# A change to a kernel

A Trainium2 kernel in raw Bass. Each change is traced through the code before it is run; then its result is given, and at the end why.

## The inputs

From the reference program:

~~~python
kernel_name = 'mk_decoder_postln_d2_seqx_r4_151b4e'
~~~

The reference program's inputs, by name, type and shape:

~~~text
x: float32 [16, 128, 512]
ctx_2048: float32 [16, 128, 512]
L0_attn_wq_down: float32 [512, 192]
L0_attn_q_norm_w: float32 [192]
L0_attn_wq_up: float32 [192, 2048]
L0_attn_wq_rope: float32 [192, 1024]
L0_attn_wkv_down: float32 [512, 128]
L0_attn_kv_norm_w: float32 [128]
L0_attn_wkv_up: float32 [128, 4096]
L0_attn_wk_rope: float32 [512, 64]
L0_attn_wo: float32 [2048, 512]
L0_xattn_W_q: float32 [128, 512]
L0_xattn_W_kv: float32 [128, 1024]
L0_xattn_W_out: float32 [512, 128]
L0_xattn_b_out: float32 [128]
L0_ffn_in_gamma: float32 [512]
L0_ffn_in_beta: float32 [512]
L0_ffn_agg_w: float32 [512, 512]
L0_ffn_agg_b: float32 [512]
L0_ffn_pn_gamma: float32 [512]
L0_ffn_pn_beta: float32 [512]
L0_ffn_d1_w: float32 [512, 2048]
L0_ffn_d1_b: float32 [2048]
L0_ffn_d2_w: float32 [2048, 512]
L0_ffn_d2_b: float32 [512]
L0_ffn_bc_w: float32 [512, 512]
L0_ffn_bc_b: float32 [512]
L0_ffn_gate_w: float32 [512, 512]
L0_ffn_gate_b: float32 [512]
L0_ffn_out_gamma: float32 [512]
L0_ffn_out_beta: float32 [512]
L1_attn_Wq: float32 [512, 512]
L1_attn_bq: float32 [512]
L1_attn_Wk: float32 [512, 512]
L1_attn_bk: float32 [512]
L1_attn_Wv: float32 [512, 512]
L1_attn_bv: float32 [512]
L1_attn_Wo: float32 [512, 512]
L1_attn_bo: float32 [512]
L1_xattn_w: float32 [512]
L1_xattn_u: float32 [512]
L1_ffn_w1: float32 [2048, 512]
L1_ffn_w2: float32 [512, 2048]
~~~

## The kernel

This version passes the check below. Parts that the changes do not touch are left out, as marked.

~~~python
from contextlib import ExitStack
import concourse.bass as bass
from concourse import mybir
F32 = mybir.dt.float32
F32R = mybir.dt.float32r
BF16 = mybir.dt.bfloat16
ACT = mybir.ActivationFunctionType
ALU = mybir.AluOpType
X = mybir.AxisListType.X
B, T, D = 16, 128, 512
NC = D // 128
H0, QR, KVR, DN, DR = 16, 192, 128, 128, 64
# ... lines 13 to 17 left out
    def __init__(self, ctx, nc, name, uses, shared=None):
# ... lines 19 to 22 left out
        self.before = {}
# ... lines 24 to 27 left out
        self.after = {u: self.before[u] + parts for u, parts in uses}
# ... lines 29 to 35 left out
class Steps:
    def __init__(self, ctx, nc, name, steps):
        self.sem = ctx.enter_context(nc.semaphore(name))
        self.steps = steps.split()
        self.n = len(self.steps)
        self.given = 0
    def did(self, step):
        assert self.steps[self.given % self.n] == step, (step, self.steps[self.given % self.n])
        self.given += 1
        return self.sem, 1
    def at(self, b, step):
        return b * self.n + self.steps.index(step) + 1
# ... lines 48 to 50 left out
def wait_apart(eng, sem, value, tick):
    eng.wait_ge(sem, value)
    eng.sem_inc(tick, 1)
def reciprocal_deviation(pool, moments, at, steps, b, var, rstd, power, eps, tick, one="eps", two="rstd"):
    wait_apart(pool, moments, at, tick)
# ... lines 56 to 58 left out
def layer0_attention(nc, dram):
    with ExitStack() as ctx:
        def sb(name, shape, dt=F32):
            return ctx.enter_context(nc.sbuf_tensor(name, shape, dt))
        def sem(name):
            return ctx.enter_context(nc.semaphore(name))
# ... lines 65 to 182 left out
        at = Bank(ctx, nc, "at", [("x", 1), ("c", 4), ("p0", 1), ("p1", 1), ("p2", 1), ("p3", 1), ("k0", 1), ("k1", 1)])
# ... lines 184 to 195 left out
        rms_ready = Steps(ctx, nc, "rms_steps", "eps rstd")
# ... lines 197 to 202 left out
        n1_rstd = Steps(ctx, nc, "norm1_rstd_steps", "eps rstd")
# ... lines 204 to 215 left out
        n2_rstd = Steps(ctx, nc, "norm2_rstd_steps", "eps rstd")
# ... lines 217 to 557 left out
        def _(dve):
            for bank in banks:
                dve.engine_nop().then_inc(bank.drained, START)
            def attn(b, s):
# ... lines 562 to 596 left out
                if s - 2 in SC:
                    g = SC.index(s - 2)
                    dve.wait_ge(a_exp, b * 4 + g + 1)
                    dve.reciprocal(ainv[:, g, :], asum[:, g, :]).then_inc(a_inv, 1)
# ... lines 601 to 620 left out
            def inverse(b, t):
                bank = xs[t % 2]
                dve.wait_ge(bank.drained, bank.read(b, f"s{t}"))
                dve.reciprocal(xinv[:, t % 4:t % 4 + 1], xsum[:, t % 4:t % 4 + 1]).then_inc(x_inv, 1)
# ... lines 625 to 753 left out
def thought(nc, dram, W, ident, identb, tick, tick2, second_in):
    with ExitStack() as ctx:
        def sb(name, shape, dt=F32):
            return ctx.enter_context(nc.sbuf_tensor(name, shape, dt))
# ... lines 758 to 785 left out
        with ExitStack() as c:
            act_s = Steps(c, nc, "first_scalar", "tT")
            dve_s = Steps(c, nc, "first_vector", "stats moments normed scaled t th")
            pool_s = Steps(c, nc, "first_gpsimd", "power ones eps rstd")
            pe_s = Steps(c, nc, "first_tensor", "t agg")
# ... lines 791 to 805 left out
            def _(pool):
                pool.memset(power[:], -0.5).then_inc(*pool_s.did("power"))
                pool.memset(ones[:], 1.0).then_inc(*pool_s.did("ones"))
                pool.wait_ge(dve_s.sem, dve_s.at(0, "moments"))
# ... lines 810 to 813 left out
            def _(dve):
                dve.wait_ge(weights_in, 64)
                dve.bn_stats(st[:, 0:6], th[:]).then_inc(*dve_s.did("stats"))
                dve.wait_ge(dve_s.sem, dve_s.at(0, "stats"))
                dve.bn_aggr(st[:, 6:8], st[:, 0:6]).then_inc(*dve_s.did("moments"))
# ... lines 819 to 843 left out
        with ExitStack() as c:
            act_s = Steps(c, nc, "steps_scalar", "g0 g1 w1b g2 w2b g3")
            dve_s = Steps(c, nc, "steps_vector", "stats moments normed scaled t biased "
                          "sum1 mean1 inv1 a10 a11 a12 a13 shift1 diag1 sum2 mean2 inv2 a2 shift2 diag2")
            pool_s = Steps(c, nc, "steps_gpsimd", "eps rstd")
# ... lines 849 to 871 left out
            def _(pool):
                with pool.Fori(0, K_STEPS) as k:
                    reciprocal_deviation(pool, dve_s.sem, dve_s.at(k, "moments"), pool_s, k, st[:, 7:8], rs[:],
                                         power[:], 1e-6, tick)
            @block.vector
            def _(dve):
# ... lines 878 to 887 left out
                with dve.Fori(0, K_STEPS) as k:
                    dve.wait_ge(dy.drained, k * 1 + START)
                    dve.bn_stats(st[:, 0:6], th[:]).then_inc(*dve_s.did("stats"))
                    wait_apart(dve, dve_s.sem, dve_s.at(k, "stats"), tick2)
                    dve.bn_aggr(st[:, 6:8], st[:, 0:6]).then_inc(*dve_s.did("moments"))
# ... lines 893 to 906 left out
                    dve.reciprocal(winv[:], wscale[:]).then_inc(*dve_s.did("inv1"))
                    dve.wait_ge(dve_s.sem, dve_s.at(k, "inv1"))
# ... lines 909 to 925 left out
                    dve.reciprocal(winv[:, 0:1], wscale[:, 0:1]).then_inc(*dve_s.did("inv2"))
# ... lines 927 to 1033 left out
        with ExitStack() as c:
            steps = Steps(c, nc, "last_steps", "turned tT bc summed halved")
# ... lines 1036 to 1061 left out
                dve.wait_ge(steps.sem, steps.at(0, "bc"))
                dve.tensor_tensor(t[:], ps[0:B, :], small["bcb"][:], ALU.add).then_inc(*order["summed"])
                dve.wait_ge(steps.sem, steps.at(0, "summed"))
                dve.tensor_scalar(t[:], t[:], 0.5, None, ALU.mult).then_inc(*order["halved"])
H1, D1 = 16, 32
def second_layer(nc, dram, W, ident, identb, tick, tick2, second_in):
    with ExitStack() as ctx:
        def sb(name, shape, dt=F32):
            return ctx.enter_context(nc.sbuf_tensor(name, shape, dt))
        def sem(name):
            return ctx.enter_context(nc.semaphore(name))
        gate, wq, wk, wv = (W[n] for n in ("gate", "wq1", "wk1", "wv1"))
        wo = sb("wo1", [128, NC, D])
        rows = {n: sb(n, [128, D]) for n in ("gb", "og", "ob", "bo")}
        cols = {n: sb(n, [128, 4]) for n in ("bq", "bk", "bv", "wu", "ww")}
        causal = sb("causal2", [128, 128])
        power = sb("power2", [128, 1])
        wreset = sb("wreset", [128, NC, T])
        reset = sb("reset", [128, NC, T])
        x2 = sb("x2t", [128, D])
        hb = sb("hbt", [128, D])
        xT = sb("xTt", [128, NC, 128])
        tg = sb("tg", [128, D])
        r3 = sb("r3", [128, D])
        st = sb("st3", [128, 8])
        rs = sb("rs3", [128, 1])
        st4 = sb("st4", [128, 8])
        rs4 = sb("rs4", [128, 1])
        x3b = sb("x3b", [128, D])
        r4 = sb("r4", [128, D])
        x3T = sb("x3Tt", [128, NC, 128])
        qT = sb("qT1", [128, 4, 128])
        kT = sb("kT1", [128, 4, 128])
        v = sb("v1", [128, D])
        p = sb("p1", [128, 4, D])
        pT = sb("pT1", [128, 4, D])
        pmax = sb("pmax", [128, 4, 4])
        psum = sb("psum", [128, 4, 4])
        pinv = sb("pinv", [128, 4, 4])
        oT = sb("oT1", [128, 4, 128])
        x4 = sb("x4", [128, D])
        x4r = sb("x4r", [128, D])
        cx = sb("cx", [128, D])
        kk = sb("kk", [128, D])
        vv = sb("vv", [128, D])
        uk = sb("uk", [128, D])
        on = sb("on", [128, D + 1])
        pn = sb("pn", [128, D + 1])
        qn = sb("qn", [128, D + 1])
        ob_ = sb("obefore", [128, D])
        no = sb("no", [128, D])
        ae = sb("ae", [128, 2, D])
        a2 = sb("a2e2", [128, 2, D])
        r5 = sb("r5", [128, D])
        x5 = sb("x5", [128, D])
        st5 = sb("st5", [128, 8])
        rs5 = sb("rs5", [128, 1])
        sc = sb("sc", [128, 8])
        tq = sb("tq", [128, D])
        hmax = sb("hmax", [128, 4])
        xq = sb("xq", [128, D], BF16)
        xqT = sb("xqT", [128, NC, 128], BF16)
        h = sb("h1", [128, HID])
        hq = sb("hq", [128, HID], BF16)
        hqT = sb("hqT", [128, NH, 128], BF16)
        e = Bank(ctx, nc, "e", [("x2T", 1), ("gate", 1)])
        f = [Bank(ctx, nc, "f0", [("x3T", 1), ("s0", 1), ("p0", 1), ("o", 1), ("y", 1)]),
             Bank(ctx, nc, "f1", [("q", 1), ("s1", 1), ("p1", 1)]),
             Bank(ctx, nc, "f2", [("k", 1), ("s2", 1), ("p2", 1)]),
             Bank(ctx, nc, "f3", [("v", 1), ("s3", 1), ("p3", 1)])]
        kv = Bank(ctx, nc, "kv", [("kT", 1), ("vT", 1)])
        g = [Bank(ctx, nc, "g0", [("wkv", 1), ("h0", 1), ("h2", 1), ("t0", 1), ("t2", 1), ("y", 1)]),
             Bank(ctx, nc, "g1", [("xq", 1), ("h1", 1), ("h3", 1), ("t1", 1), ("t3", 1)])]
        weights_in = sem("second_weights_loaded")
        wo_in = sem("output_matrix_loaded")
        set_up = sem("recurrence_tables_made")
        x2_in, hb_in, cx_in, stored = sem("x2_loaded"), sem("half_broadcast_loaded"), sem("ctx2_loaded"), sem("out_stored")
# ... lines 1139 to 1145 stand in the diff
        A3 = Steps(ctx, nc, "stage3_scalar", "x4r expo expn")
        P3 = Steps(ctx, nc, "stage3_gpsimd", "uk before wo ev")
        D4 = Steps(ctx, nc, "stage4_vector", "stats moments x5 amax clip inv127 s127 m127 round bound "
                   "hm0 hm1 hm2 hm3 hmax hclip hinv hs127 hm127 hround0 hbound0 hround1 hbound1 scaled stats6 moments6 out")
        A4 = Steps(ctx, nc, "stage4_scalar", "xq g0 g1 g2 g3 hq0 hq1")
        P4 = Steps(ctx, nc, "stage4_gpsimd", "eps rstd eps6 rstd6")
        SLOTS = 9
        def pipeline(eng, stages):
            def iteration(i):
                for s in range(SLOTS):
                    for lead, stage in stages:
                        if not isinstance(i, int) or 0 <= i + lead < B:
                            stage(i + lead, s)
            for i in range(-4, 0):
                iteration(i)
            with eng.Fori(0, B - 4) as i:
                iteration(i)
            for i in range(B - 4, B):
                iteration(i)
        def first(b):
            return isinstance(b, int) and b == 0
        block = ctx.enter_context(nc.Block())
        def row(name, b):
            return dram[name][bass.ds(b, 1)].rearrange("o p n -> (o p) n") if not isinstance(b, int) else dram[name][b]
        @block.sync
        def _(sp):
            sp.dma_start(x2[:], dram["x2"][0]).then_inc(x2_in, 16)
            sp.dma_start(wo[:], dram["wo1"]).then_inc(wo_in, 16)
            sp.dma_start(hb[:], dram["hb"][0:1, :].to_broadcast([128, D])).then_inc(hb_in, 16)
            sp.dma_start(cx[:], dram["ctx"][0]).then_inc(cx_in, 16)
            for n, tile in rows.items():
                sp.dma_start(tile[:], dram[n].to_broadcast([128, D])).then_inc(weights_in, 16)
            for n, tile in cols.items():
                sp.dma_start(tile[:], dram[n]).then_inc(weights_in, 16)
            def next_x2(b, s):
                if s == 1 and not (isinstance(b, int) and b == B - 1):
                    sp.wait_ge(D1_.sem, D1_.at(b, "x2sum"))
                    sp.wait_ge(x2_in, b * 16 + 16)
                    sp.dma_start(x2[:], row("x2", b + 1)).then_inc(x2_in, 16)
                    sp.wait_ge(hb_in, b * 16 + 16)
                    sp.dma_start(hb[:], dram["hb"][bass.ds(b + 1, 1), :].to_broadcast([128, D])).then_inc(hb_in, 16)
            def next_ctx(b, s):
                if s == 1 and not (isinstance(b, int) and b == B - 1):
                    sp.wait_ge(kv.filled, kv.full(b, "vT"))
                    sp.wait_ge(cx_in, b * 16 + 16)
                    sp.dma_start(cx[:], row("ctx", b + 1)).then_inc(cx_in, 16)
            def store(b, s):
                if s == 8:
                    sp.wait_ge(D4.sem, D4.at(b, "out"))
                    sp.dma_start(row("out", b), r5[:]).then_inc(stored, 16)
            pipeline(sp, ((0, store), (1, next_ctx), (3, next_x2)))
            sp.wait_ge(stored, B * 16 + START)
        @block.tensor
        def _(pe):
            def turn(bank, use, b, src, to=None):
                pe.wait_ge(bank.drained, bank.empty(b, use))
                half = src.dtype == BF16
                dst = bank.t[:].bitcast(BF16) if half else bank.t[:]
                for c in range(4):
                    mm = pe.transpose(dst[:, c * 128:(c + 1) * 128], src[:, c * 128:(c + 1) * 128],
                                      identb[:] if half else ident[:])
                mm.then_inc(bank.filled, 1)
            def stage1(b, s):
                if s == 5:
                    pe.wait_ge(x2_in, b * 16 + 16)
                    turn(e, "x2T", b, x2[:])
                if s == 6:
                    pe.wait_ge(e.drained, e.read(b, "x2T"))
                    for c in range(NC):
                        mm = pe.matmul(e.t[:], xT[:, c, :], gate[:, c, :], start=(c == 0), stop=(c == NC - 1))
                    mm.then_inc(e.filled, 1)
            def stage2a(b, s):
                if s == 4:
                    pe.wait_ge(D1_.sem, D1_.at(b, "x3"))
                    turn(f[0], "x3T", b, r3[:])
                if s == 5:
                    pe.wait_ge(f[0].drained, f[0].read(b, "x3T"))
# ... lines 1223 to 1242 left out
            def stage2b(b, s):
# ... lines 1244 to 1262 left out
            def stage3(b, s):
                if s == 0:
                    pe.wait_ge(D2.sem, D2.at(b, "x4"))
                    turn(kv, "kT", b, x4[:])
# ... lines 1267 to 1269 left out
            def stage4(b, s):
# ... lines 1271 to 1276 left out
                if s in (3, 4):
                    if s == 3:
                        pe.wait_ge(g[1].drained, g[1].read(b, "xq"))
                    for n in (2 * s - 6, 2 * s - 5):
                        bank = g[n % 2]
                        pe.wait_ge(bank.drained, bank.empty(b, f"h{n}"))
                        for c in range(NC):
                            mm = pe.matmul(bank.t[:], xqT[:, c, :], W["w1q"][:, c, n * D:(n + 1) * D],
                                           start=(c == 0), stop=(c == NC - 1))
                        mm.then_inc(bank.filled, 1)
                if s == 6:
                    for n in range(4):
                        pe.wait_ge(A4.sem, A4.at(b, f"hq{n // 2}"))
                        turn(g[n % 2], f"t{n}", b, hq[:, n * D:(n + 1) * D])
                if s == 7:
                    pe.wait_ge(g[1].drained, g[1].read(b, "t3"))
                    pe.wait_ge(g[0].drained, g[0].empty(b, "y"))
                    for c in range(NH):
                        mm = pe.matmul(g[0].t[:], hqT[:, c, :], W["w2q"][:, c, :], start=(c == 0), stop=(c == NH - 1))
                    mm.then_inc(g[0].filled, 1)
            pe.wait_ge(second_in, 4 * 16)
            pipeline(pe, ((1, stage3), (2, stage2b), (3, stage2a), (4, stage1), (0, stage4)))
        @block.scalar
        def _(act):
            def drain(bank, use, b, out, **kw):
                act.wait_ge(bank.filled, bank.full(b, use))
                src = bank.t[:].bitcast(BF16)[:, 0:D] if out.dtype == BF16 else bank.t[:]
                act.activation(out, src, ACT.Copy, **kw).then_inc(bank.drained, 1)
            def flat(t):
                return t.rearrange("p c m -> p (c m)")
            def stage1(b, s):
                if s == 5:
                    drain(e, "x2T", b, flat(xT[:]))
                if s == 6:
                    act.wait_ge(e.drained, e.read(b, "gate"))
                    act.activation(tg[:], tg[:], ACT.Tanh, scale=0.5).then_inc(*A1.did("tanh"))
            def stage2a(b, s):
                if s == 4:
                    drain(f[0], "x3T", b, flat(x3T[:]))
                if s == 5:
                    drain(f[3], "v", b, v[:])
                if s == 7:
                    for j in range(4):
                        act.wait_ge(D2.sem, D2.at(b, f"max{j}"))
                        for m in range(4):
                            tile = p[:, j, m * 128:(m + 1) * 128]
                            ex = act.activation(tile, tile, ACT.Exp, bias=pmax[:, j, m:m + 1], accum_out=psum[:, j, m:m + 1])
                        ex.then_inc(*A2.did(f"exp{j}"))
            def stage2b(b, s):
                if s in (0, 1):
                    for j in (2 * s, 2 * s + 1):
                        drain(f[j], f"p{j}", b, pT[:, j, :])
            def stage3(b, s):
                if s == 0:
                    drain(kv, "kT", b, kk[:])
                if s == 1:
                    if not first(b):
                        act.wait_ge(g[0].drained, g[0].read(b - 1, "wkv"))
                    act.activation(x4r[:], x4[:], ACT.Copy).then_inc(*A3.did("x4r"))
                if s == 2:
                    act.wait_ge(D3.sem, D3.at(b, "e"))
                    act.activation(ae[:], ae[:], ACT.Exp).then_inc(*A3.did("expo"))
                    act.wait_ge(D3.sem, D3.at(b, "e2"))
                    act.activation(a2[:], a2[:], ACT.Exp).then_inc(*A3.did("expn"))
            def stage4(b, s):
                if s == 2:
                    act.wait_ge(D4.sem, D4.at(b, "bound"))
                    act.activation(xq[:], tq[:], ACT.Copy, bias=-MAGIC).then_inc(*A4.did("xq"))
                    drain(g[1], "xq", b, flat(xqT[:]))
                if s == 4:
                    for n in range(4):
                        act.wait_ge(g[n % 2].drained, g[n % 2].read(b, f"h{n}"))
                        act.activation(h[:, n * D:(n + 1) * D], h[:, n * D:(n + 1) * D], ACT.Gelu_apprx_tanh)\
                            .then_inc(*A4.did(f"g{n}"))
                if s == 6:
                    for n in range(2):
                        act.wait_ge(D4.sem, D4.at(b, f"hbound{n}"))
                        act.activation(hq[:, n * HID // 2:(n + 1) * HID // 2], h[:, n * HID // 2:(n + 1) * HID // 2], ACT.Copy,
                                       bias=-MAGIC).then_inc(*A4.did(f"hq{n}"))
                    for n in (0, 2):
                        drain(g[0], f"t{n}", b, flat(hqT[:, 4 * n:4 * n + 4, :]))
            pipeline(act, ((0, stage4), (1, stage3), (2, stage2b), (3, stage2a), (4, stage1)))
        @block.gpsimd
        def _(pool):
            cst = Steps(ctx, nc, "constants_gpsimd", "power causal reset w z mask r resets")
            pool.memset(power[:], -0.5).then_inc(*cst.did("power"))
            pool.memset(causal[:], 0.0).then_inc(*cst.did("causal"))
            pool.memset(reset[:], 0.0).then_inc(*cst.did("reset"))
            pool.memset(on[:, 0:1], 0.0).then_inc(*cst.did("w"))
            pool.memset(pn[:, 0:1], 0.0)
            pool.memset(qn[:, 0:1], 0.0).then_inc(*cst.did("z"))
            pool.wait_ge(cst.sem, cst.at(0, "z"))
            pool.affine_select(out=causal[:], in_=causal[:], compare_op=ALU.is_ge, fill=MASKED, base=0,
                               pattern=[[-1, 128]], channel_multiplier=1).then_inc(*cst.did("mask"))
            pool.memset(reset[:, :, 0:1], NEVER).then_inc(*cst.did("r"))
            pool.wait_ge(weights_in, 9 * 16)
            pool.wait_ge(cst.sem, cst.at(0, "r"))
            pool.tensor_tensor(wreset[:], reset[:], cols["ww"][:].rearrange("p (c o) -> p c o", o=1)
                               .to_broadcast([128, NC, T]), ALU.add).then_inc(*cst.did("resets"))
            pool.wait_ge(cst.sem, cst.at(0, "resets"))
            pool.sem_inc(set_up, 1)
            def stage1(b, s):
                if s == 7:
                    reciprocal_deviation(pool, D1_.sem, D1_.at(b, "moments"), P1, b, st[:, 7:8], rs[:], power[:], 1e-6,
                                         tick, "epsf", "rstdf")
                if s == 8:
                    pool.wait_ge(D1_.sem, D1_.at(b, "normed"))
                    pool.tensor_tensor(r3[:], r3[:], rows["og"][:], ALU.mult).then_inc(*P1.did("og"))
                    pool.wait_ge(P1.sem, P1.at(b, "og"))
                    pool.tensor_tensor(r3[:], r3[:], rows["ob"][:], ALU.add).then_inc(*P1.did("ob"))
            def stage1b(b, s):
                if s == 1:
                    reciprocal_deviation(pool, D1_.sem, D1_.at(b, "moments3"), P1, b, st[:, 7:8], rs[:], power[:], 1e-5,
                                         tick, "eps3", "rstd3")
            def stage2a(b, s):
                if s == 4:
                    pool.wait_ge(D1_.sem, D1_.at(b, "x3"))
# ... lines 1394 to 1402 stand in the diff
                        op.then_inc(*P2.did(f"norm{j}"))
            def stage2b(b, s):
                if s == 2:
                    reciprocal_deviation(pool, D2.sem, D2.at(b, "moments"), P2, b, st4[:, 7:8], rs4[:], power[:], 1e-5,
                                         tick)
            def stage3(b, s):
                if s == 0:
                    pool.wait_ge(kv.drained, kv.read(b, "kT"))
                    pool.tensor_tensor(uk[:].rearrange("p (c t) -> p c t", c=NC), kk[:].rearrange("p (c t) -> p c t", c=NC),
                                       cols["wu"][:].rearrange("p (c o) -> p c o", o=1).to_broadcast([128, NC, T]),
                                       ALU.add).then_inc(*P3.did("uk"))
                if s == 1:
                    pool.wait_ge(D3.sem, D3.at(b, "on"))
                    pool.tensor_tensor(ob_[:], on[:, 0:D], reset[:].rearrange("p c t -> p (c t)"), ALU.add)\
                        .then_inc(*P3.did("before"))
                    pool.wait_ge(P3.sem, P3.at(b, "before"))
                    pool.tensor_tensor(a2[:, 0, :].rearrange("p (c t) -> p c t", c=NC),
                                       ob_[:].rearrange("p (c t) -> p c t", c=NC),
                                       cols["ww"][:].rearrange("p (c o) -> p c o", o=1).to_broadcast([128, NC, T]),
                                       ALU.add).then_inc(*P3.did("wo"))
                if s == 3:
                    pool.wait_ge(A3.sem, A3.at(b, "expo"))
                    pool.tensor_tensor(uk[:], ae[:, 1, :], vv[:], ALU.mult).then_inc(*P3.did("ev"))
            def stage4(b, s):
                if s == 0:
                    reciprocal_deviation(pool, D4.sem, D4.at(b, "moments"), P4, b, st5[:, 7:8], rs5[:], power[:], 1e-5,
                                         tick, "eps", "rstd")
                if s == 7:
                    reciprocal_deviation(pool, D4.sem, D4.at(b, "moments6"), P4, b, st5[:, 7:8], rs5[:], power[:], 1e-5,
                                         tick, "eps6", "rstd6")
            pipeline(pool, ((0, stage4), (1, stage3), (2, stage2b), (3, stage1b), (3, stage2a), (4, stage1)))
        @block.vector
        def _(dve):
            for bank in [e, *f, kv, *g]:
                dve.engine_nop().then_inc(bank.drained, START)
            dve.engine_nop().then_inc(stored, START)
            dve.wait_ge(weights_in, 9 * 16)
            dve.wait_ge(set_up, 1)
            def wide(ap):
                return ap.rearrange("p (c t) -> p c t", c=4)
            def each(ap):
                return ap.rearrange("p (c o) -> p c o", o=1).to_broadcast([128, 4, 128])
            def moments(steps, b, tile, stats, one, two):
                dve.bn_stats(stats[:, 0:6], tile).then_inc(*steps.did(one))
                wait_apart(dve, steps.sem, steps.at(b, one), tick2)
                dve.bn_aggr(stats[:, 6:8], stats[:, 0:6]).then_inc(*steps.did(two))
            def after(steps, b, step):
                dve.wait_ge(steps.sem, steps.at(b, step))
            def stage1(b, s):
                if s == 6:
                    dve.wait_ge(e.filled, e.full(b, "gate"))
                    dve.tensor_tensor(tg[:], e.t[:], rows["gb"][:], ALU.add).then_inc(e.drained, 1)
                if s == 7:
                    dve.wait_ge(A1.sem, A1.at(b, "tanh"))
                    dve.wait_ge(hb_in, b * 16 + 16)
                    if not first(b):
                        dve.wait_ge(f[0].filled, f[0].full(b - 1, "x3T"))
                        dve.wait_ge(P2.sem, P2.at(b - 1, "x3b"))
                    dve.scalar_tensor_tensor(r3[:], tg[:], 1.0, hb[:], ALU.add, ALU.mult).then_inc(*D1_.did("gsum"))
                    after(D1_, b, "gsum")
                    dve.tensor_tensor(r3[:], r3[:], x2[:], ALU.add).then_inc(*D1_.did("mixed"))
                    after(D1_, b, "mixed")
                    moments(D1_, b, r3[:], st, "stats", "moments")
                if s == 8:
                    dve.wait_ge(P1.sem, P1.at(b, "rstdf"))
                    dve.tensor_scalar(r3[:], r3[:], st[:, 6:7], rs[:, 0:1], ALU.subtract, ALU.mult)\
                        .then_inc(*D1_.did("normed"))
            def stage1b(b, s):
                if s == 1:
                    dve.wait_ge(P1.sem, P1.at(b, "ob"))
                    dve.tensor_tensor(r3[:], r3[:], x2[:], ALU.add).then_inc(*D1_.did("x2sum"))
                    after(D1_, b, "x2sum")
                    moments(D1_, b, r3[:], st, "stats3", "moments3")
                if s == 2:
                    dve.wait_ge(P1.sem, P1.at(b, "rstd3"))
                    dve.tensor_scalar(r3[:], r3[:], st[:, 6:7], rs[:, 0:1], ALU.subtract, ALU.mult).then_inc(*D1_.did("x3"))
            def stage2a(b, s):
                if s == 5:
                    for bank, use, out, bias in ((f[1], "q", qT, "bq"), (f[2], "k", kT, "bk")):
                        dve.wait_ge(bank.filled, bank.full(b, use))
                        dve.tensor_tensor(out[:], wide(bank.t[:]), each(cols[bias][:]), ALU.add).then_inc(bank.drained, 1)
                if s == 6:
                    for j in range(4):
                        dve.wait_ge(f[j].filled, f[j].full(b, f"s{j}"))
                        dve.scalar_tensor_tensor(wide(p[:, j, :]), wide(f[j].t[:]), float(D1) ** -0.5, spread(causal[:], 4),
                                                 ALU.mult, ALU.add).then_inc(f[j].drained, 1)
# ... lines 1489 to 1497 stand in the diff
                    dve.tensor_tensor(oT[:], wide(f[0].t[:]), each(cols["bv"][:]), ALU.add).then_inc(f[0].drained, 1)
                if s == 2:
                    dve.wait_ge(f[0].filled, f[0].full(b, "y"))
                    dve.wait_ge(P2.sem, P2.at(b, "x3b"))
                    dve.tensor_tensor(r4[:], f[0].t[:], x3b[:], ALU.add).then_inc(f[0].drained, 1)
                    dve.wait_ge(f[0].drained, f[0].read(b, "y"))
                    moments(D2, b, r4[:], st4, "stats", "moments")
                if s == 3:
                    dve.wait_ge(P2.sem, P2.at(b, "rstd"))
                    if not first(b):
                        dve.wait_ge(kv.filled, kv.full(b - 1, "kT"))
                        dve.wait_ge(A3.sem, A3.at(b - 1, "x4r"))
                    dve.tensor_scalar(x4[:], r4[:], st4[:, 6:7], rs4[:, 0:1], ALU.subtract, ALU.mult).then_inc(*D2.did("x4"))
            def stage3(b, s):
                if s == 0:
                    dve.wait_ge(kv.drained, kv.read(b, "kT"))
                    dve.tensor_tensor_scan(on[:, 1:D + 1], wreset[:].rearrange("p c t -> p (c t)"), kk[:], NEVER,
                                           ALU.add, ALU.max).then_inc(*D3.did("on"))
                if s == 1:
                    dve.wait_ge(kv.filled, kv.full(b, "vT"))
                    dve.tensor_copy(vv[:], kv.t[:]).then_inc(kv.drained, 1)
                if s == 2:
                    dve.wait_ge(P3.sem, P3.at(b, "before"))
                    if not first(b):
                        dve.wait_ge(g[0].filled, g[0].full(b - 1, "wkv"))
                    dve.tensor_tensor(no[:], ob_[:], uk[:], ALU.max).then_inc(*D3.did("no"))
                    after(D3, b, "no")
                    dve.tensor_tensor(ae[:, 0, :], ob_[:], no[:], ALU.subtract).then_inc(*D3.did("a"))
                    dve.tensor_tensor(ae[:, 1, :], uk[:], no[:], ALU.subtract).then_inc(*D3.did("e"))
                    dve.wait_ge(P3.sem, P3.at(b, "wo"))
                    dve.tensor_tensor(a2[:, 0, :], a2[:, 0, :], on[:, 1:D + 1], ALU.subtract).then_inc(*D3.did("a2"))
                    dve.tensor_tensor(a2[:, 1, :], kk[:], on[:, 1:D + 1], ALU.subtract).then_inc(*D3.did("e2"))
                if s == 3:
                    dve.wait_ge(A3.sem, A3.at(b, "expn"))
                    dve.tensor_tensor(kk[:], a2[:, 1, :], vv[:], ALU.mult).then_inc(*D3.did("e2v"))
                    after(D3, b, "e2v")
                    dve.tensor_tensor_scan(pn[:, 1:D + 1], a2[:, 0, :], kk[:], 0.0, ALU.mult, ALU.add)\
                        .then_inc(*D3.did("p"))
                    dve.tensor_tensor_scan(qn[:, 1:D + 1], a2[:, 0, :], a2[:, 1, :], 0.0, ALU.mult, ALU.add)\
                        .then_inc(*D3.did("q"))
                if s == 4:
                    after(D3, b, "q")
                    dve.tensor_tensor(no[:], ae[:, 0, :], pn[:, 0:D], ALU.mult).then_inc(*D3.did("ap"))
                    after(D3, b, "ap")
                    dve.wait_ge(P3.sem, P3.at(b, "ev"))
                    dve.tensor_tensor(no[:], no[:], uk[:], ALU.add).then_inc(*D3.did("num"))
                    dve.tensor_tensor(kk[:], ae[:, 0, :], qn[:, 0:D], ALU.mult).then_inc(*D3.did("aq"))
                    after(D3, b, "aq")
                    dve.tensor_tensor(kk[:], kk[:], ae[:, 1, :], ALU.add).then_inc(*D3.did("den"))
                if s == 5:
                    after(D3, b, "den")
                    dve.reciprocal(kk[:], kk[:]).then_inc(*D3.did("inv"))
                    after(D3, b, "inv")
                    dve.tensor_tensor(no[:], no[:], kk[:], ALU.mult).then_inc(*D3.did("y"))
            def stage4(b, s):
                def scales(n, steps):
                    top, clip, inv, s127, m127 = steps
                    k = slice(n, n + 1)
                    after(D4, b, top)
                    dve.tensor_scalar(sc[:, k], sc[:, k], 1e-5, None, ALU.max).then_inc(*D4.did(clip))
                    after(D4, b, clip)
                    dve.reciprocal(sc[:, n + 1:n + 2], sc[:, k]).then_inc(*D4.did(inv))
                    after(D4, b, inv)
                    dve.tensor_scalar(sc[:, n + 2:n + 3], sc[:, n + 1:n + 2], 127.0, None, ALU.mult).then_inc(*D4.did(s127))
                    dve.tensor_scalar(sc[:, n + 3:n + 4], sc[:, k], 1.0 / 127.0, None, ALU.mult).then_inc(*D4.did(m127))
                def quantise(tile, out, n, steps):
                    m127, rnd, bound = steps
                    after(D4, b, m127)
                    dve.tensor_scalar(out, tile, sc[:, n + 2:n + 3], MAGIC, ALU.mult, ALU.add).then_inc(*D4.did(rnd))
                    after(D4, b, rnd)
                    dve.tensor_scalar(out, out, MAGIC + 127.0, MAGIC - 128.0, ALU.min, ALU.max).then_inc(*D4.did(bound))
                def chunk_maximum(n):
                    dve.wait_ge(A4.sem, A4.at(b, f"g{n}"))
                    dve.tensor_reduce(hmax[:, n:n + 1], h[:, n * D:(n + 1) * D], X, ALU.max, apply_absolute_value=True)\
                        .then_inc(*D4.did(f"hm{n}"))
                if s == 0:
                    dve.wait_ge(g[0].filled, g[0].full(b, "wkv"))
                    dve.wait_ge(A3.sem, A3.at(b, "x4r"))
                    dve.tensor_tensor(x5[:], g[0].t[:], x4r[:], ALU.add).then_inc(g[0].drained, 1)
                    dve.wait_ge(g[0].drained, g[0].read(b, "wkv"))
                    moments(D4, b, x5[:], st5, "stats", "moments")
                if s == 1:
                    dve.wait_ge(P4.sem, P4.at(b, "rstd"))
                    dve.tensor_scalar(x5[:], x5[:], st5[:, 6:7], rs5[:, 0:1], ALU.subtract, ALU.mult).then_inc(*D4.did("x5"))
                    after(D4, b, "x5")
                    dve.tensor_reduce(sc[:, 0:1], x5[:], X, ALU.max, apply_absolute_value=True).then_inc(*D4.did("amax"))
                    scales(0, "amax clip inv127 s127 m127".split())
                    quantise(x5[:], tq[:], 0, "m127 round bound".split())
                if s in (3, 4):
                    for n in (2 * s - 6, 2 * s - 5):
                        bank = g[n % 2]
                        dve.wait_ge(bank.filled, bank.full(b, f"h{n}"))
                        dve.scalar_tensor_tensor(h[:, n * D:(n + 1) * D], bank.t[:], sc[:, 3:4],
                                                 W["s1"][:, n * D:(n + 1) * D], ALU.mult, ALU.mult).then_inc(bank.drained, 1)
                if s == 5:
                    for n in range(4):
                        chunk_maximum(n)
                    after(D4, b, "hm3")
                    dve.tensor_reduce(sc[:, 4:5], hmax[:], X, ALU.max).then_inc(*D4.did("hmax"))
                    scales(4, "hmax hclip hinv hs127 hm127".split())
                    for n in range(2):
                        half = h[:, n * HID // 2:(n + 1) * HID // 2]
                        quantise(half, half, 4, ("hm127", f"hround{n}", f"hbound{n}"))
                if s == 6:
                    for n in (1, 3):
                        dve.wait_ge(g[1].filled, g[1].full(b, f"t{n}"))
                        dve.tensor_copy(hqT[:, 4 * n:4 * n + 4, :].rearrange("p c m -> p (c m)"),
                                        g[1].t[:].bitcast(BF16)[:, 0:D]).then_inc(g[1].drained, 1)
                if s == 7:
                    dve.wait_ge(g[0].filled, g[0].full(b, "y"))
                    dve.wait_ge(stored, b * 16 + START)
                    dve.scalar_tensor_tensor(r5[:], g[0].t[:], sc[:, 7:8], W["s2"][:], ALU.mult, ALU.mult)\
                        .then_inc(g[0].drained, 1)
                    dve.wait_ge(g[0].drained, g[0].read(b, "y"))
                    dve.tensor_tensor(r5[:], r5[:], x5[:], ALU.add).then_inc(*D4.did("scaled"))
                    after(D4, b, "scaled")
                    moments(D4, b, r5[:], st5, "stats6", "moments6")
# ... lines 1615 to 1621 stand in the diff
        def sb(name, shape, dt=F32):
            return ctx.enter_context(nc.sbuf_tensor(name, shape, dt))
        W = {"w1q": sb("w1q", [128, NC, HID], BF16), "w2q": sb("w2q", [128, NH, D], BF16),
             "s1": sb("s1", [128, HID]), "s2": sb("s2", [128, D])}
        W.update({n: sb(n, [128, NC, D]) for n in ("gate", "wq1", "wk1", "wv1")})
        second_in = ctx.enter_context(nc.semaphore("second_matrices_loaded"))
        ident = sb("identf", [128, 128])
        identb = sb("identb", [128, 128], BF16)
        tick = ctx.enter_context(nc.semaphore("gpsimd_waits2"))
        tick2 = ctx.enter_context(nc.semaphore("vector_waits2"))
        with ExitStack() as c:
            made = c.enter_context(nc.semaphore("identities_made"))
            block = c.enter_context(nc.Block())
            @block.gpsimd
            def _(pool):
                pool.memset(ident[:], 0.0).then_inc(made, 1)
                pool.memset(identb[:], 0.0).then_inc(made, 1)
                pool.wait_ge(made, 2)
                for m in (ident, identb):
                    pool.affine_select(out=m[:], in_=m[:], compare_op=ALU.not_equal, fill=1.0, base=0,
                                       pattern=[[-1, 128]], channel_multiplier=1).then_inc(made, 1)
        thought(nc, dram, W, ident, identb, tick, tick2, second_in)
        second_layer(nc, dram, W, ident, identb, tick, tick2, second_in)
def layouts(i):
    import numpy as np
    a = {k: np.asarray(v) for k, v in i.items()}
    rows = lambda w: np.ascontiguousarray(w.reshape(-1, 128, w.shape[1]).transpose(1, 0, 2))
    up = a["L0_attn_wkv_up"].reshape(KVR, H0, DN + 128)
    freq = np.float32(1.0) / np.float32(10000.0) ** (np.arange(0, DR, 2, dtype=np.float32) / np.float32(DR))
    angle = np.outer(np.arange(T, dtype=np.float32), freq)
    scale = np.float32(1.0) / np.sqrt(np.float32(DN + DR))
    cos, sin = np.cos(angle), np.sin(angle)
    out = {
        "x": a["x"], "ctx": a["ctx_2048"],
        "wd": rows(np.concatenate([a["L0_attn_wq_down"], a["L0_attn_wkv_down"], a["L0_attn_wk_rope"]], axis=1)),
        "wqT": a["L0_attn_wq_up"].reshape(QR, H0, DN).transpose(2, 1, 0),
        "wkT": up[:, :, :DN].transpose(2, 1, 0),
        "wvT": up[:, :, DN:].transpose(2, 1, 0),
        "wo0": a["L0_attn_wo"].reshape(H0, 128, D).transpose(1, 0, 2),
        "wqr": a["L0_attn_wq_rope"].reshape(2, QC, H0 * DR).transpose(1, 0, 2),
        "qnw": a["L0_attn_q_norm_w"].reshape(2, QC).T,
        "kvnw": a["L0_attn_kv_norm_w"].reshape(KVR, 1),
        "cosk": cos, "sink": sin,
        "cosq": np.tile(np.repeat((cos * scale).T, 2, axis=0), (2, 1)),
        "sinq": np.tile(np.repeat((sin * scale).T, 2, axis=0), (2, 1)),
        "wqx": a["L0_xattn_W_q"], "wkvx": a["L0_xattn_W_kv"],
        "wox": a["L0_xattn_W_out"].reshape(HX, DX, 128).transpose(1, 0, 2),
        "bout": a["L0_xattn_b_out"].reshape(128, 1),
    }
    line = lambda name: a[name].reshape(1, -1)
    column = lambda name: a[name].reshape(NC, 128).T
    out.update({
        "ing": line("L0_ffn_in_gamma"), "inb": line("L0_ffn_in_beta"), "aggb": line("L0_ffn_agg_b"),
        "png": line("L0_ffn_pn_gamma"), "pnb": line("L0_ffn_pn_beta"), "d1b": line("L0_ffn_d1_b"),
        "d2b": line("L0_ffn_d2_b"), "bcb": line("L0_ffn_bc_b"), "gb": line("L0_ffn_gate_b"),
        "og": line("L0_ffn_out_gamma"), "ob": line("L0_ffn_out_beta"), "bo": line("L1_attn_bo"),
        "agg": rows(a["L0_ffn_agg_w"]), "bc": rows(a["L0_ffn_bc_w"]), "gate": rows(a["L0_ffn_gate_w"]),
        "d1": rows(a["L0_ffn_d1_w"]), "d2": rows(a["L0_ffn_d2_w"]),
        "w1": a["L1_ffn_w1"].reshape(K_STEPS, 4, 128, D).transpose(0, 2, 1, 3),
        "w2": a["L1_ffn_w2"].reshape(K_STEPS, 128, HID),
        "wq1": rows(a["L1_attn_Wq"].T), "wk1": rows(a["L1_attn_Wk"].T), "wv1": rows(a["L1_attn_Wv"].T),
        "wo1": rows(a["L1_attn_Wo"].T),
        "bq": column("L1_attn_bq"), "bk": column("L1_attn_bk"), "bv": column("L1_attn_bv"),
        "wu": column("L1_xattn_u"), "ww": column("L1_xattn_w"),
    })
    return {k: np.ascontiguousarray(v) for k, v in out.items()}
def kernel(**inputs):
    import concourse.bacc as bacc
    from concourse.bass_utils import run_bass_kernel_spmd
    nc = bacc.Bacc("TRN2", target_bir_lowering=False, num_devices=1)
    arrays = layouts(inputs)
    dram = {k: nc.dram_tensor(f"dram_{k}_in", v.shape, mybir.dt.from_np(v.dtype), kind="ExternalInput").ap()
            for k, v in arrays.items()}
    dram["out"] = nc.dram_tensor("out", (B, T, D), F32, kind="ExternalOutput").ap()
    dram["x2"] = nc.dram_tensor("dram_x2", (B, T, D), F32, kind="Internal").ap()
    dram["hb"] = nc.dram_tensor("dram_hb", (B, D), F32, kind="Internal").ap()
    build(nc, dram)
    result = run_bass_kernel_spmd(nc, [{f"dram_{k}_in": v for k, v in arrays.items()}], core_ids=[0])
    return result.results[0]["out"]
~~~

## The check

Each version is built for the chip and then run in the instruction-level simulator with its race detector on. The run must end, and the outputs must be finite and agree with the reference within bounds. A version can fail by a data race, a semaphore race, a deadlock, NaN or inf, wrong values, a read of memory that it has not written, or a refusal by the build. The simulator fills memory that was never written with NaN and refuses most reads of bytes that still belong to an earlier tile. The race detector takes semaphore waits and drains, with what follows from them, as order. Queue order serves between TensorE's matmuls and transposes, except in the row-tile case below; on another engine it does not order a compute instruction's write after an earlier compute instruction's read, whatever the distance. It also counts as data races, when nothing orders them, two engines on one PSUM bank and 32-partition quadrant, reads included; two matmuls from different row tiles of one tiling mode into one bank and quadrant; and two Pool instructions in which different Q7 cores both read or both write the same 16 partitions, the cores being counted from each operand's start partition. A wait on an engine's compute instruction covers its earlier compute instructions. Most reads of SBUF or PSUM bytes last written under another tensor's name are refused, padding included.

## Change 1, to the kernel above

~~~diff
--- before.py
+++ after.py
@@ -1139,7 +1139,7 @@
         D1_ = Steps(ctx, nc, "stage1_vector", "gsum mixed stats moments normed x2sum stats3 moments3 x3")
         A1 = Steps(ctx, nc, "stage1_scalar", "tanh")
         P1 = Steps(ctx, nc, "stage1_gpsimd", "epsf rstdf og ob eps3 rstd3")
-        D2 = Steps(ctx, nc, "stage2_vector", "max0 max1 max2 max3 inv stats moments x4")
+        D2 = Steps(ctx, nc, "stage2_vector", "max0 max1 max2 max3 inv0 inv1 stats moments x4")
         A2 = Steps(ctx, nc, "stage2_scalar", "exp0 exp1 exp2 exp3")
         P2 = Steps(ctx, nc, "stage2_gpsimd", "x3b norm0 norm1 norm2 norm3 eps rstd")
         D3 = Steps(ctx, nc, "stage3_vector", "on no a e a2 e2 e2v p q ap num aq den inv y")
@@ -1394,9 +1394,9 @@
                     if not first(b):
                         pool.wait_ge(f[0].drained, f[0].read(b - 1, "y"))
                     pool.tensor_tensor(x3b[:], r3[:], rows["bo"][:], ALU.add).then_inc(*P2.did("x3b"))
-                if s == 8:
-                    wait_apart(pool, D2.sem, D2.at(b, "inv"), tick)
-                    for j in range(4):
+                if s in (7, 8):
+                    wait_apart(pool, D2.sem, D2.at(b, f"inv{s - 7}"), tick)
+                    for j in (2 * s - 14, 2 * s - 13):
                         for m in range(4):
                             tile = p[:, j, m * 128:(m + 1) * 128]
                             op = pool.tensor_scalar(tile, tile, pinv[:, j, m:m + 1], 1.0, ALU.mult, ALU.mult)
@@ -1489,9 +1489,10 @@
                         dve.wait_ge(f[j].drained, f[j].read(b, f"s{j}"))
                         dve.tensor_reduce(pmax[:, j, :], wide(p[:, j, :]), X, ALU.max, negate=True)\
                             .then_inc(*D2.did(f"max{j}"))
-                if s == 8:
-                    dve.wait_ge(A2.sem, A2.at(b, "exp3"))
-                    dve.reciprocal(pinv[:], psum[:]).then_inc(*D2.did("inv"))
+                if s in (7, 8):
+                    n = s - 7
+                    dve.wait_ge(A2.sem, A2.at(b, f"exp{2 * n + 1}"))
+                    dve.reciprocal(pinv[:, 2 * n:2 * n + 2, :], psum[:, 2 * n:2 * n + 2, :]).then_inc(*D2.did(f"inv{n}"))
             def stage2b(b, s):
                 if s == 1:
                     dve.wait_ge(f[0].filled, f[0].full(b, "o"))
@@ -1615,7 +1616,7 @@
                 if s == 8:
                     dve.wait_ge(P4.sem, P4.at(b, "rstd6"))
                     dve.tensor_scalar(r5[:], r5[:], st5[:, 6:7], rs5[:, 0:1], ALU.subtract, ALU.mult).then_inc(*D4.did("out"))
-            pipeline(dve, ((0, stage4), (1, stage3), (2, stage2b), (3, stage1b), (3, stage2a), (4, stage1)))
+            pipeline(dve, ((4, stage1), (0, stage4), (1, stage3), (2, stage2b), (3, stage1b), (3, stage2a)))
 def build(nc, dram):
     layer0_attention(nc, dram)
     with ExitStack() as ctx:
~~~

### Trace

1. The diff in order.
 - Hunk 1: the D2 list swaps `inv` for `inv0 inv1`, so n goes from 8 to 9.
 - Hunk 2: Pool `stage2a` normalises `p[:, 0:2]` in slot 7 and `p[:, 2:4]` in slot 8, each behind its own `inv` step.
 - Hunk 3: Vector `stage2a` takes the reciprocal of `psum` into `pinv` in two halves, slots 7 and 8, behind `exp1` and `exp3`.
 - Hunk 4: on Vector, `stage1` (lead 4) moves from last to first within each slot.

2. Does the step list still match issue order, given the assertion in `did`? In iteration i, Vector gives D2 `stats`, `moments` (slot 2) and `x4` (slot 3) for b=i+2, then `max0..max3` (slot 6), `inv0` (7), `inv1` (8) for i+3. Iteration i+1 continues with `stats` for i+3. For b=0: i=-3 gives steps 1 to 6, i=-2 gives 7 to 9. For b=15: `max0` is value 136, `x4` is 144. P2 gives `x3b` (slot 4), `norm0 norm1` (7), `norm2 norm3` (8), then `eps rstd` in slot 2 of the next trip: the order of its list. D1_ order is untouched, since `stage1` uses slots 6 to 8 and `stage1b` slots 1 and 2. No printed line still names D2 `inv`.

3. Indices. For s=7, `2 * s - 14, 2 * s - 13` is 0, 1; for s=8 it is 2, 3. On Vector n=0 writes `pinv[:, 0:2, :]` behind `exp1`; n=1 writes `pinv[:, 2:4, :]` behind `exp3`. All 16 columns are covered. The operands are SBUF fp32 from partition 0, on Vector and Pool.

4. Is `psum` complete for the first half? ScalarE attaches `A2.did("exp1")` to the fourth Exp of j=1. That wait covers the earlier Exps, so 8 columns are written before `reciprocal` reads them. Meanwhile `exp2` and `exp3` write columns of j=2, 3: disjoint. Next sample, ScalarE writes `psum` only after `D2.at(b, "max0")`, a later D2 value than the last `inv1`, so both earlier reads are covered.

5. Can Pool normalise `p` while ScalarE is still exponentiating it? Pool waits on `inv0`; Vector issued that after waiting on `exp1`, so the writes of `p[:, 0:2]` precede Pool's in-place write by transitivity. The concurrent Exps touch `p[:, 2:4]`. The second half follows through `inv1` and `exp3`.

6. WAR on `pinv`: Vector writes the halves for b+1 one iteration after Pool read them for b. Between the two, `stage2b` slot 3 has `dve.wait_ge(P2.sem, P2.at(b, "rstd"))`, and `rstd` comes after `norm3` on Pool. A wait covers earlier Pool instructions, so the reads are closed. The TensorE lines that consume `norm` steps are left out; their step names did not change.

7. Does the new Pool position deadlock in slot 7? Pool now runs `stage4` (`moments6`), `stage2a` (`inv0`), then `stage1` (`moments`, giving `rstdf`). Vector slot 7 runs `stage1`, `stage4`, `stage2a`, and the question is whether any of these needs slot-7 Pool work.
 - `stage1` waits on `tanh`, `hb_in`, `x3T` of b-1 and `x3b` of b-1. The last two come from slot 4.
 - `stage4` waits on `y` and `stored`.
 - `stage2a` waits on `exp1`, which needs `max1` from slot 6.
 None needs it, so Vector finishes slot 7 and Pool follows.

8. Slot 8: Vector first waits for `rstdf`, given at the end of Pool's slot 7, then for `rstd6`, given at its start, then for `exp3`. Pool's slot 8 waits for `inv1`, then `normed`; Vector issues `normed` before `inv1` without needing either from Pool. No cycle.

9. Slot 6 is the delicate one for the move: Vector now waits for `e.full(b, "gate")` before it reads the scores and before it copies `t1`, `t3`. TensorE's list puts `stage2a`, `stage1`, then `stage4`, so the gate product precedes the `t` transposes that need Vector's slot-6 copies. Its own wait, `e.read(b, "x2T")`, comes from ScalarE slot 5. Ahead of it stand the score matmuls, left out. By the bank lists, `s0..s3` each go to their own bank, following `x3T`, `q`, `k`, `v`, all drained in slots 4 and 5. On that printed evidence they do not need Vector's slot-6 score reads.

10. ScalarE slot 6: `stage4` needs `hbound` (Vector slot 5) and drains `t0`, `t2`; TensorE gets there past the gate, and `t1` before `t2` needs only `h3` drained in slot 4. Then ScalarE's `tanh` needs Vector's `tg` add. `t3` needs `t1` copied, which Vector does right after that add. Every chain ends.

11. Did `stage1` lose an order that the stages formerly ahead of it supplied?
 - `tg`: its last reader is the `gsum` of b-1, waited by `after(D1_, b, "gsum")`; the earlier tanh was waited too.
 - `r3`: TensorE's read and Pool's `x3b` read are waited by name in slot 7, and `x3T` filled implies `x3` done.
 - `st`: Pool's read for `rstd3` was waited in slot 2; Vector's own read in `x3` is closed by that same `x3T` chain.
 - `x2`: the gate wait carries TensorE's `x2_in` wait.
 - `hb`: waited by name; its reload waits for `x2sum`, which follows `gsum`.

12. For b=0 at i=-4 only `stage1` runs, and `first(b)` skips the two waits with nothing earlier to order. At i=12 to 15 `stage1` falls outside B and Vector issues the rest in the old order. A loop trip, i=5, pairs `stage1` of 9 with `stage2a` of 8; slot 7 waits for `x3T` of 8, filled in slot 4.

13. PSUM: the move changes when bank e is read, but the read still follows the gate's fill, and the next `x2T` goes through `e.drained`. The Trainium skill's PSUM page makes two engines on one bank and quadrant an error; here each access stays behind filled or drained. The tick semaphore gains one increment a sample, which no printed line waits on.

14. Forecast: no fault found. The riskiest access is Vector's early `gsum` write of `r3`, closed by the waits on `f[0].full(b - 1, "x3T")` and `x3b`. The riskiest wait is the slot-6 gate wait, closed by TensorE issuing `stage1` before `stage4`. The residual doubt lies in the unprinted TensorE lines. The version should pass.

Verdict before the run: it passes the check (chance of passing: 90 in 100).

### Result

The version passed the check.

## Why change 1 passed

A near version deadlocked:

~~~text
DeadlockException: Deadlock detected!
simulate(): machine quiescent with 7 timeline(s) still parked — deadlock:
  Core 0: DVE waits for PE, PE waits for ACT, ACT waits for DVE.
  The program has branches, so an instruction said to be still to come may never run.
  Core 0: DVE is stuck at I-8391 (TensorCopy, kernel.py:1605): g1_filled (Sem206) is 3 and must be >= 4. PE I-6396 (Matmult, kernel.py:1205) adds 1 on each pass of its loop, and PE is stuck in that loop at I-6539; 24 more instructions would add to it.
[cut]
~~~

From that version to this one:

~~~diff
--- before.py
+++ after.py
@@ -1356,5 +1356,5 @@
                     for n in (0, 2):
                         drain(g[0], f"t{n}", b, flat(hqT[:, 4 * n:4 * n + 4, :]))
-            pipeline(act, ((1, stage3), (2, stage2b), (3, stage2a), (4, stage1), (0, stage4)))
+            pipeline(act, ((0, stage4), (1, stage3), (2, stage2b), (3, stage2a), (4, stage1)))
         @block.gpsimd
         def _(pool):
@@ -1617,5 +1617,5 @@
                     dve.wait_ge(P4.sem, P4.at(b, "rstd6"))
                     dve.tensor_scalar(r5[:], r5[:], st5[:, 6:7], rs5[:, 0:1], ALU.subtract, ALU.mult).then_inc(*D4.did("out"))
-            pipeline(dve, ((0, stage4), (1, stage3), (2, stage2b), (3, stage1b), (3, stage2a), (4, stage1)))
+            pipeline(dve, ((4, stage1), (0, stage4), (1, stage3), (2, stage2b), (3, stage1b), (3, stage2a)))
 def build(nc, dram):
     layer0_attention(nc, dram)
~~~

The change could most easily have broken in slot 6, where Vector, TensorE and ScalarE all wait on one another. Vector now starts that slot with `dve.wait_ge(e.filled, e.full(b, "gate"))` and the `tg` add. TensorE reaches the gate product before the `t` transposes, because its list puts `stage1` before `stage4`. ScalarE, with `stage4` first, issues `hq0` and `hq1` and drains `t0` and `t2` before it waits for the gate drain ahead of `tanh`.

The near version had the opposite order on both queues: ScalarE `stage1` before `stage4`, Vector `stage4` before `stage1`. Its `g1_filled` is 3 (`xq`, `h1`, `h3` of sample 0) and must be 4, which is `t1`. Vector waits for `t1`. TensorE, likely at `A4.at(b, f"hq{n // 2}")`, waits for ScalarE. ScalarE, likely at `e.read(b, "gate")`, waits for the `tg` add, which Vector holds behind its `t1` copy.

Both hunks cut that ring; either alone looks enough from the code, though the near version with one of them is not run. The rule comes from the code and the message: each queue issues in order, so its stage order forms wait edges.

The split reciprocal holds through `exp1`/`inv0` and `exp3`/`inv1`.

On a chip. No chip run of this version is shown, and a pass in the simulator leaves that open.

The trace in hindsight. Steps 9 and 10 decided it: they trace the slot-6 ring on which the near version hung, and the gate-before-transpose order on TensorE is the true reason that Vector may take `stage1` first. One false detail is in step 10, "`t1` before `t2` needs only `h3` drained in slot 4": that turn also waits on `hq{n // 2}`, here `hq0`, already met for `t0`, so the conclusion stands. The recounts agree: 9 steps, `max0` of sample 15 at 136, `x4` at 144. Step 9 rested on left-out score matmuls and step 6 left out the TensorE users of the `norm` steps; the pass settles both doubts for the simulator.

To carry over. When the stage order of a software pipeline changes on one engine, list for each slot what every engine waits for before its next stage, and check that the stage orders on the queues close no ring, here `tg` add, `t1` copy, `hq0`, `tanh`.
